# A change to a kernel

A Trainium2 kernel in raw Bass. Each change is traced through the code before it is run; then its result is given, and at the end why.

## The inputs

From the reference program:

~~~python
kernel_name = 'mk_perceiver_d2_seqx_r8_442a14'
~~~

The reference program's inputs, by name, type and shape:

~~~text
x: float32 [64, 32, 512]
ctx_4096: float32 [64, 257, 512]
L0_xattn_Wq: float32 [1536, 512]
L0_xattn_Wk: float32 [384, 512]
L0_xattn_Wv: float32 [384, 512]
L0_xattn_Wo: float32 [512, 1536]
L0_attn_wq: float32 [512, 512]
L0_attn_wk: float32 [512, 128]
L0_attn_wv: float32 [512, 128]
L0_attn_wo: float32 [512, 512]
L0_ffn_weight: float32 [512, 512]
L0_ffn_bias: float32 [512]
L0_ffn_lora_A: float32 [3, 16, 512]
L0_ffn_lora_B: float32 [3, 512, 16]
L0_ffn_lora_start_indices: int32 [4]
L1_xattn_conv_w: float32 [1, 2, 7]
L1_xattn_bn_gamma: float32 [1]
L1_xattn_bn_beta: float32 [1]
L1_attn_w_qkv: float32 [768, 512]
L1_attn_b_qkv: float32 [768]
L1_attn_w_o: float32 [512, 256]
L1_attn_b_o: float32 [512]
L1_ffn_W: float32 [512, 512]
L1_ffn_mask: bool [512, 512]
~~~

## The kernel

This version passes the check below. Parts that the changes do not touch are left out, as marked.

~~~python
from contextlib import ExitStack
import numpy as np
import concourse.bass as bass
from concourse import mybir
F32 = mybir.dt.float32
I32 = mybir.dt.int32
U8 = mybir.dt.uint8
ALU = mybir.AluOpType
ACT = mybir.ActivationFunctionType
AX = mybir.AxisListType
P = 128
B, L, D = 64, 32, 512
CTX = 257
DC = D // P
TB = P // L
NT = B // TB
EPS = 1e-5
KVH, G, HD = 4, 4, 96
KW = KVH * HD
NKT = KW // P
S = CTX + L
TAIL = L + 1
PAIR = 2 * TAIL
TAIL_LOADS = 2 + 2 * TB
XSCALE = 1.0 / float(np.sqrt(np.float32(HD)))
TOPK = 20
GONE = -3.0e38
VH = KW // 2
V_FILLS = ((1, 6), (7, 5), (3, 4), (2,))
# ... lines 30 to 36 stand in the diff
AQ, AKV = AKVH * AG * AD, AKVH * AD
QKH = AKVH * (AG + 1)
ASCALE = 0.25
NLR, BIAS_ROW = 48, 64
EARLY_LOADS, LATE_LOADS = 7, 11
TAPS = 7
EH, EW = 8, 256
def wait(eng, sem, value):
    if not isinstance(value, int) or value > 0:
        eng.wait_ge(sem, value)
def build_program(nc, a):
    ctx = ExitStack()
    with ctx:
        def sb(name, shape, dt=F32):
            return ctx.enter_context(nc.sbuf_tensor(name, shape, dt))
        def sem(name):
            return ctx.enter_context(nc.semaphore(name))
        X = sb("X", [P, NT * D])
        mask = sb("mask", [P, DC, B * L], U8)
        ident = sb("ident", [P, P])
        neghalf = sb("neghalf", [P, 1])
        early = {k: sb(k, shape) for k, shape in (
            ("w_qkv", [P, DC, AQ + 2 * AKV]), ("w_o", [P, AG, D]), ("w_ffn", [P, DC, D]), ("loraA", [P, DC, NLR]),
            ("cos", [P, AD]), ("sin", [P, AD]),
            ("causal", [P, L]),
            ("block16", [P, 4]),
            ("jmask", [P, TB]),
            ("adapter", [NLR, B]),
            ("band", [P, 2, 3 * P]))}
        early_in = sem("early_in")
        square_in = sem("square_in")
        n1 = norm_sems(sem, "n1")
        qkv_filled = sem("l0_qkv_filled")
        ps = ctx.enter_context(nc.psum_tensor("psLane", [P, LANES, 1024], F32))
        def x_tile(t):
            return X[:, bass.ts(t, D)]
        phase_a(nc, a, X, mask, ident, neghalf, x_tile, ps, early, early_in, square_in, n1, qkv_filled)
        phase_rest(nc, a, X, mask, ident, neghalf, x_tile, ps, early, early_in, square_in, n1, qkv_filled)
def phase_a(nc, a, X, mask, ident, neghalf, x_tile, ps, early, early_in, square_in, n1, qkv_filled):
    ctx = ExitStack()
    with ctx:
        def sb(name, shape, dt=F32):
            return ctx.enter_context(nc.sbuf_tensor(name, shape, dt))
        def sem(name):
            return ctx.enter_context(nc.semaphore(name))
        WqT = sb("WqT", [P, DC, NKT * G * P])
        WkT = sb("WkT", [P, DC, KW])
        WvT = sb("WvT", [P, DC, KW])
        WoT = sb("WoT", [P, NKT * G, D])
        clast = sb("clast", [P, DC, B])
        hid = sb("hid", [P, TB, DC, CTX])
        xn = sb("xn", [P, D])
        xnT = sb("xnT", [P, DC, P])
        QT = sb("QT", [HD, KVH, TB, G * L])
        KT = sb("KT", [P, 2, KVH, S])
        V = sb("V", [P, 2, 2, KW])
        spare = [early[k][:].rearrange("p c n -> p (c n)") for k in ("w_ffn", "w_o")]
        vweights = spare[0][:, 0:8 * VH].rearrange("p (i c n) -> p i c n", i=4, c=2)
        vproducts = spare[1][:, 0:7 * VH].rearrange("p (i n) -> p i n", i=7)
        vsums = [spare[i // 2][:, (8 - i // 2) * VH + 2 * P * (i % 2):][:, 0:2 * P].rearrange("p (c n) -> p c n", c=2)
                 for i in range(4)]
        spare_k = early["w_qkv"][:].rearrange("p c n -> p (c n)")
        kweights = spare_k[:, 0:8 * P].rearrange("p (i c n) -> p i c n", i=4, c=2)
        kproducts = spare_k[:, 8 * P:15 * P].rearrange("p (i n) -> p i n", i=7)
        KTtail = spare_k[:, 15 * P:15 * P + KVH * TAILS].rearrange("p (g n) -> p g n", g=KVH)
        xnK = spare_k[:, 15 * P + KVH * TAILS:15 * P + (KVH + DC) * TAILS].rearrange("p (c j n) -> p c j n", c=DC, j=TB)
        Vlat = sb("Vlat", [P, KW])
        Vtail = sb("Vtail", [PAIR, TB, 2, 2 * HD])
        probs = sb("probs", [P, KVH, S])
        probsT = sb("probsT", [P, 2, 2, P])
        probsTail = sb("probsTail", [PAIR, 2, P])
        tails = sb("tails", [P, 2, 2, TAIL])
        unit = sb("unit", [P, 2])
        O = sb("O", [P, KW])
        OT = sb("OT", [P, NKT, G, TB, L])
# ... lines 112 to 146 left out
        wk_in = sem("wk_in")
# ... lines 148 to 155 left out
        kv_evac = sem("kv_evac")
        vweight_step = sem("vweight_step")
        kweight_step = sem("kweight_step")
# ... lines 159 to 161 left out
        vsum_step = sem("vsum_step")
# ... lines 163 to 181 left out
        def kv(t, n):
            if isinstance(t, int) and t == 0 and n < 7:
                return 1 + n
            if isinstance(t, int) and t == -1 and n > 28:
                return 8 + n - 29
            return 6 + 34 * t + n
        def kv_bank(t, n):
            return (kv(t, n) if isinstance(t, int) else n) % 2
# ... lines 190 to 193 left out
        def m_ot(t, j):
            return 6 * t + 1 + j if j < TB - 1 else 6 * (t + 1) - 1 - (1 if isinstance(t, int) and t == NT - 1 else 0)
        def m_proj(t):
            return m_ot(t, TB - 1) + 1
        def m_xt(t):
            return 6 * (t - 1) + 4 if not (isinstance(t, int) and t == 0) else 0
# ... lines 200 to 206 left out
        def _(sp):
# ... lines 208 to 227 left out
            sp.wait_ge(vlast_out, 16)
            def load_tail(t):
                wait(sp, av_done, 16 * t)
                vlast = vlast_dram[bass.ts(t, TB), :].rearrange("(a j) (h n) -> a j h n", a=1, h=2)
                for odd in range(2):
                    at, cols = TAIL * odd, slice(HD * odd, HD * odd + HD)
                    sp.dma_start(Vtail[at:at + 1, :, :, cols], vlast[:, :, :, cols]).then_inc(vtail_in, 16)
                wait(sp, kv_evac, kv(t - 1, 28) + 1)
                for j in range(TB):
                    vlat = Vlat[L * j:L * j + L, :].rearrange("p (h n) -> p h n", h=2)
                    for odd in range(2):
                        at, cols = TAIL * odd + 1, slice(HD * odd, HD * odd + HD)
                        sp.dma_start(Vtail[at:at + L, j, :, cols], vlat[:, :, cols]).then_inc(vtail_in, 16)
            load_tail(0)
            for j in range(2, TB):
                sp.dma_start(hid[:, j, :, 0:CTX], a["ctxT"][j]).then_inc(ctx_in[j], 16)
            sp.dma_start(x_v[:, 1:2], a["x"][:, 1:2]).then_inc(x1_in, 16)
            sp.dma_start(WoT[:], a["WoT"]).then_inc(wo_in, 16)
            sp.dma_start(x_v[:, 2:NT], a["x"][:, 2:NT]).then_inc(x_in, 16)
            def body(t, first, last):
                if last:
                    for k, name in (("loraA", "loraA"),
                                    ("cos", "cos"), ("sin", "sin"), ("causal", "causal"), ("block16", "block16"),
                                    ("jmask", "jmask")):
                        sp.dma_start(early[k][:], a[name]).then_inc(early_in, 16)
                    sp.wait_ge(kt_ready, B)
                    sp.dma_start(early["w_qkv"][:], a["w_qkv0"]).then_inc(early_in, 16)
                    sp.wait_ge(kv_filled, kv(NT - 1, 27) + 1)
                    sp.wait_ge(v_ready, 4 * B)
                    for k, name in (("w_o", "w_o0"), ("w_ffn", "w_ffn0")):
                        sp.dma_start(early[k][:], a[name]).then_inc(square_in, 16)
                    return
                for j in range(TB):
                    sp.wait_ge(kv_filled, kv(t, 7 * j + 6) + 1)
                    sp.wait_ge(topk_step, 8 * (TB * t + j) + 2)
                    sp.dma_start(hid[:, j, :, 0:CTX], a["ctxT"][TB * (t + 1) + j]).then_inc(ctx_in[j], 16)
                load_tail(t + 1)
            over_tiles(sp, body)
        @block.gpsimd
        def _(pool):
            pool.memset(neghalf[:], -0.5).then_inc(zero_done, 1)
            pool.memset(top_last[:], GONE).then_inc(zero_done, 1)
            pool.memset(Vtail[:], 0.0).then_inc(zero_done, 1)
            pool.memset(unit[:], 1.0).then_inc(zero_done, 1)
            pool.wait_ge(zero_done, 4)
            def rstd_of(t):
                wait(pool, xn_ready, t)
                pool.wait_ge(veps_ready, t + 1)
                pool.tensor_tensor(rstd[:], veps[:], neghalf[:], ALU.pow).then_inc(rstd_ready, 1)
            def next_rstd():
                pool.wait_ge(xn_ready, NT)
                norm_rstd(pool, n1, 0, 0, small0, neghalf)
            def gather_tails(t, j, h):
                b = TB * t + j
                pool.wait_ge(exp_done, 4 * b + 2 * h + 2)
                wait(pool, pt_filled, 4 * b + 2 * h - 2)
                own = probs[:, 2 * h:2 * h + 2, 2 * P:S]
                pool.tensor_tensor(tails[:, h], own, unit[:].unsqueeze(2).to_broadcast([P, 2, TAIL]), ALU.mult).then_inc(tails_ready, 1)
            def combine_weights():
                block = lambda k, n: WvT[:, 2 * k:2 * k + 2, VH * n:VH * n + VH]
                for c in range(DC):
                    pool.wait_ge(wv_in[c], 16)
                pool.tensor_tensor(vweights[:, 0], block(0, 1), block(0, 0), ALU.subtract).then_inc(vweight_step, 1)
                pool.tensor_tensor(vweights[:, 2], block(1, 1), block(0, 1), ALU.subtract).then_inc(vweight_step, 1)
                pool.wait_ge(vweight_step, 2)
                pool.tensor_tensor(vweights[:, 1], block(1, 1), vweights[:, 0], ALU.subtract).then_inc(vweight_step, 1)
                pool.wait_ge(vweight_step, 3)
                pool.tensor_tensor(vweights[:, 3], vweights[:, 1], block(1, 0), ALU.subtract).then_inc(vweight_step, 1)
            def combine_k_weights():
                block = lambda k, n: WkT[:, 2 * k:2 * k + 2, P * n:P * n + P]
                pool.wait_ge(wk_in, 16)
                pool.tensor_tensor(kweights[:, 0], block(0, 1), block(0, 0), ALU.subtract).then_inc(kweight_step, 1)
                pool.tensor_tensor(kweights[:, 2], block(1, 1), block(0, 1), ALU.subtract).then_inc(kweight_step, 1)
                pool.wait_ge(kweight_step, 2)
# ... lines 302 to 319 stand in the diff
                pool.wait_ge(kpost_step, 3 * b + 2)
                pool.tensor_tensor(w4, w2, k_product(5), ALU.add).then_inc(kpost_step, 1)
                pool.tensor_tensor(k_block(j, 1, 1), w3, k_product(5), ALU.add).then_inc(k_ready, 1)
            def k_third(t, j):
                b = TB * t + j
                pool.tensor_tensor(k_block(j, 1, 0), w3, k_product(4), ALU.subtract).then_inc(k_ready, 1)
                pool.wait_ge(kpost_step, 3 * b + 3)
                pool.tensor_tensor(k_block(j, 0, 1), w4, k_product(3), ALU.add).then_inc(k_ready, 1)
            def sum_rows(t, j):
                b = TB * t + j
                rows = lambda s, k: hid[:, j, 2 * k:2 * k + 2, P * s:P * s + P]
                pool.wait_ge(ctx_in[j], 16 * (t + 1))
                before = (t, 7 * j - 1) if j else (t - 1, 27)
                if not (isinstance(t, int) and (t, j) == (0, 0)):
                    pool.wait_ge(kv_filled, kv(*before) + 1)
                pool.tensor_tensor(vsums[0], rows(1, 0), rows(1, 1), ALU.add).then_inc(vsum_step, 1)
                pool.tensor_tensor(vsums[2], rows(0, 0), rows(1, 0), ALU.subtract).then_inc(vsum_step, 1)
                pool.wait_ge(vsum_step, 4 * b + 2)
                pool.tensor_tensor(vsums[1], vsums[0], rows(0, 0), ALU.subtract).then_inc(vsum_step, 1)
                pool.wait_ge(vsum_step, 4 * b + 3)
                pool.tensor_tensor(vsums[3], rows(0, 1), vsums[1], ALU.subtract).then_inc(vsum_step, 1)
            at = {n: 2 * f + i for f, fill in enumerate(V_FILLS) for i, n in enumerate(fill)}
            product = lambda n: vproducts[:, at[n], :]
            u2, u3, u4 = product(6), product(7), product(6)
            def v_block(j, s, n):
                return V[:, j % 2, s, VH * n:VH * n + VH]
            def add_first(t, j):
                b = TB * t + j
                pool.wait_ge(kv_evac, kv(t, 7 * j + 3) + 1)
                pool.tensor_tensor(u2, product(1), product(6), ALU.add).then_inc(vpost_step, 1)
                pool.wait_ge(kv_evac, kv(t, 7 * j + 4) + 1)
                pool.wait_ge(vpost_step, 3 * b + 1)
                pool.tensor_tensor(u3, u2, product(7), ALU.add).then_inc(vpost_step, 1)
                pool.wait_ge(vpost_step, 3 * b + 2)
                pool.tensor_tensor(u4, u2, product(5), ALU.add).then_inc(vpost_step, 1)
                wait(pool, av_done, 4 * b - 4)
                pool.tensor_tensor(v_block(j, 1, 1), u3, product(5), ALU.add).then_inc(v_ready, 1)
            def add_second(t, j):
                b = TB * t + j
                pool.wait_ge(kv_evac, kv(t, 7 * j + 5) + 1)
                pool.wait_ge(vpost_step, 3 * b + 3)
                pool.tensor_tensor(v_block(j, 0, 1), u4, product(3), ALU.add).then_inc(v_ready, 1)
                pool.tensor_tensor(v_block(j, 1, 0), u3, product(4), ALU.subtract).then_inc(v_ready, 1)
                pool.wait_ge(kv_evac, kv(t, 7 * j + 6) + 1)
                pool.tensor_tensor(v_block(j, 0, 0), product(1), product(2), ALU.add).then_inc(v_ready, 1)
            def body(t, first, last):
                k_first(t, 0)
                k_second(t, 0)
                k_third(t, 0)
                add_first(t, 0)
                add_second(t, 0)
# ... lines 371 to 386 stand in the diff
                        if not last:
                            sum_rows(t + 1, 0)
                        gather_tails(t, j, 1)
            rstd_of(0)
            combine_weights()
            sum_rows(0, 0)
            combine_k_weights()
            over_tiles(pool, body)
        @block.tensor
        def _(pe):
            def next_bank(t, n):
                wait(pe, kv_evac, kv(t, n) - 1)
                return psKV[:, kv_bank(t, n), :]
            def xt(t):
                pe.wait_ge(xn_ready, t + 1)
                wait(pe, m_evac, m_xt(t))
                for c in range(DC):
                    mm = pe.transpose(psM[:, P * c:P * c + P], xn[:, P * c:P * c + P], ident[:])
                mm.then_inc(m_filled, 1)
            def v_latents(t):
                out = next_bank(t - 1, 28)
                pe.wait_ge(m_evac, m_xt(t) + 1)
                for c in range(DC):
                    mm = pe.matmul(out[:, 0:KW], xnT[:, c, :], WvT[:, c, :], start=(c == 0), stop=(c == DC - 1))
                mm.then_inc(kv_filled, 1)
            def q(t, k):
                out = next_bank(t - 1, kv_q(k))
                for r in range(G):
                    for c in range(DC):
                        w = P * (G * k + r)
                        mm = pe.matmul(out[:, P * r:P * r + P], WqT[:, c, w:w + P], xnT[:, c, :],
                                       start=(c == 0), stop=(c == DC - 1))
                mm.then_inc(kv_filled, 1)
            def k_product(out, j, n):
                columns = lambda s, k: lambda c: hid[:, j, 2 * k + c, P * s:P * s + P]
                summed = lambda i: lambda c: vsums[i][:, c, :]
                block = lambda k, n: lambda c: WkT[:, 2 * k + c, P * n:P * n + P]
                combined = lambda i: lambda c: kweights[:, i, c, :]
                left, right = {1: (block(0, 0), columns(0, 0)), 2: (block(1, 0), columns(0, 1)), 3: (block(1, 1), summed(3)),
                               4: (combined(3), columns(1, 1)), 5: (combined(0), summed(0)), 6: (combined(1), summed(1)),
                               7: (combined(2), summed(2))}[n]
                for c in range(2):
                    mm = pe.matmul(out, left(c), right(c), start=(c == 0), stop=(c == 1))
                return mm
            def k_part(t, j, k):
                out = next_bank(t, 7 * j + k)
# ... lines 433 to 438 stand in the diff
                for i, n in enumerate(K_FILLS[k]):
                    if n == 4 and isinstance(t, int) and (t, j) == (0, 0):
                        pe.wait_ge(kweight_step, 4)
                    if n == 5:
                        pe.wait_ge(vsum_step, sums_made + 1)
                    if n == 6:
                        pe.wait_ge(vsum_step, sums_made + 4)
                    mm = k_product(out[:, P * i:P * i + P], j, n)
                mm.then_inc(kv_filled, 1)
            def k_tail(t, f):
                out = next_bank(t - 1, kv_tail(f))
                pe.wait_ge(m_evac, m_xt(t) + 1)
                for i, k in enumerate(TAIL_FILLS[f]):
                    for c in range(DC):
                        mm = pe.matmul(out[:, TAILS * i:TAILS * i + TAILS], WkT[:, c, P * k:P * k + P],
                                       xnK[:, c].rearrange("p j n -> p (j n)"), start=(c == 0), stop=(c == DC - 1))
                mm.then_inc(kv_filled, 1)
            def v_product(out, j, n):
                rows = lambda s, k: lambda c: hid[:, j, 2 * k + c, P * s:P * s + P]
                summed = lambda i: lambda c: vsums[i][:, c, :]
                block = lambda k, n: lambda c: WvT[:, 2 * k + c, VH * n:VH * n + VH]
                combined = lambda i: lambda c: vweights[:, i, c, :]
                left, right = {1: (rows(0, 0), block(0, 0)), 2: (rows(0, 1), block(1, 0)), 3: (summed(3), block(1, 1)),
                               4: (rows(1, 1), combined(3)), 5: (summed(0), combined(0)), 6: (summed(1), combined(1)),
                               7: (summed(2), combined(2))}[n]
                for c in range(2):
                    mm = pe.matmul(out, left(c), right(c), start=(c == 0), stop=(c == 1))
                return mm
            def v_part(t, j, f):
                out = next_bank(t, 7 * j + 3 + f)
                for i, n in enumerate(V_FILLS[f]):
                    if n == 6:
                        pe.wait_ge(vsum_step, 4 * (TB * t + j) + 4)
                        if isinstance(t, int) and (t, j) == (0, 0):
                            pe.wait_ge(vweight_step, 4)
                    mm = v_product(out[:, VH * i:VH * i + VH], j, n)
                mm.then_inc(kv_filled, 1)
            def scores(t, j, h):
                b = TB * t + j
                wait(pe, exp_done, 4 * b + 2 * h)
                if h == 0:
                    pe.wait_ge(kt_ready, b + 1)
                for g in (2 * h, 2 * h + 1):
                    mm = pe.matmul(psS[:, g % 2, 0:S], QT[:, g, j, :], KT[0:HD, j % 2, g, :], start=True, stop=True)
                mm.then_inc(s_filled, 1)
            def turn_probs(t, j, g):
                at = 4 * (TB * t + j) + g
                pe.wait_ge(exp_done, at + 1)
                wait(pe, pt_evac, at - 1)
                for k in range(2):
                    mm = pe.transpose(psPT[:, g % 2, P * k:P * k + P], probs[:, g, P * k:P * k + P], ident[:])
                if g % 2:
                    pe.wait_ge(tails_ready, 2 * (TB * t + j) + g // 2 + 1)
                    mm = pe.transpose(psPT[0:PAIR, 1, 2 * P:3 * P], tails[:, g // 2].rearrange("p g n -> p (g n)"), ident[:])
                mm.then_inc(pt_filled, 1)
            def values(t, j, g):
                b = TB * t + j
                pe.wait_ge(pt_evac, 4 * b + g + 1)
                if g == 0:
                    pe.wait_ge(v_ready, 4 * b + 4)
                    pe.wait_ge(vtail_in, 16 * TAIL_LOADS * (t + 1))
                    wait(pe, o_evac, b)
                out = psO[:, HD * g:HD * g + HD]
                cols = slice(HD * g, HD * g + HD)
                pe.matmul(out, probsT[:, g % 2, 0, :], V[:, j % 2, 0, cols], start=(g % 2 == 0), stop=False)
                mm = pe.matmul(out, probsT[:, g % 2, 1, :], V[:, j % 2, 1, cols], start=False, stop=False)
                if g % 2:
                    h = g // 2
                    mm = pe.matmul(psO[:, 2 * HD * h:2 * HD * h + 2 * HD], probsTail[:, h, :], Vtail[:, j, h, :],
                                   start=False, stop=True)
                mm.then_inc(av_done, 1)
            def next_turn():
                pe.wait_ge(m_evac, m_ot(NT - 1, TB - 2) + 1)
                norm_turn(pe, n1, 0, 0, xn0, psM, ident)
            def next_qkv():
                pe.wait_ge(kv_evac, kv(NT - 1, 27) + 1)
                pe.wait_ge(n1["xnT"], 1)
                pe.wait_ge(early_in, 16 * EARLY_LOADS)
                self_qkv(pe, psKV[:, 0], psKV[:, 1], xnT, early["w_qkv"]).then_inc(qkv_filled, 1)
            def turn_out(t, j):
                if isinstance(t, int) and (t, j) == (NT - 1, TB - 1):
# ... lines 520 to 545 left out
            def body(t, first, last):
                k_part(t, 0, 0)
                k_part(t, 0, 1)
                if not first:
                    turn_out(t - 1, TB - 1)
                k_part(t, 0, 2)
                for f in range(4):
                    v_part(t, 0, f)
                if first:
                    pe.wait_ge(wq_in, 64)
                    q(0, 0)
                    q(0, 1)
                    k_tail(0, 0)
                    q(0, 2)
                    k_tail(0, 1)
                    pe.wait_ge(kv_evac, kv(-1, kv_tail(1)) + 1)
                else:
                    project(t - 1)
                for j in range(TB):
                    scores(t, j, 0)
                    if j < TB - 1:
                        k_part(t, j + 1, 0)
                        if j:
                            turn_out(t, j - 1)
                        k_part(t, j + 1, 1)
                    else:
                        v_part(t, j, 2)
                        v_part(t, j, 3)
                        turn_out(t, j - 1)
                    turn_probs(t, j, 0)
                    turn_probs(t, j, 1)
                    if j == TB - 1:
                        next_turn() if last else xt(t + 1)
                    scores(t, j, 1)
                    values(t, j, 0)
                    if j < TB - 1:
                        k_part(t, j + 1, 2)
                        values(t, j, 1)
                        if j < TB - 2:
                            v_part(t, j + 1, 0)
                            v_part(t, j + 1, 1)
                            turn_probs(t, j, 2)
                            turn_probs(t, j, 3)
                            v_part(t, j + 1, 2)
                            v_part(t, j + 1, 3)
                        else:
                            turn_probs(t, j, 2)
                            turn_probs(t, j, 3)
                            v_part(t, j + 1, 0)
                            v_part(t, j + 1, 1)
                    else:
                        if not last:
                            v_latents(t + 1)
                        values(t, j, 1)
                        if not last:
                            q(t + 1, 0)
                        turn_probs(t, j, 2)
                        turn_probs(t, j, 3)
                        if last:
                            next_qkv()
                        else:
                            q(t + 1, 1)
                            k_tail(t + 1, 0)
                            q(t + 1, 2)
                            k_tail(t + 1, 1)
                    values(t, j, 2)
                    values(t, j, 3)
                if first:
                    pe.wait_ge(wo_in, 16)
            over_tiles(pe, body)
            turn_out(NT - 1, TB - 1)
            project(NT - 1)
        @block.scalar
        def _(act):
# ... lines 620 to 634 stand in the diff
                act.wait_ge(kv_filled, kv(t - 1, kv_tail(f)) + 1)
                bank = psKV[:, kv_bank(t - 1, kv_tail(f))]
                for i, k in enumerate(TAIL_FILLS[f]):
                    for g, tile, lo, hi, at in PARTS:
                        if tile == k:
                            ins = act.activation(KTtail[at:at + hi - lo, g], bank[lo:hi, TAILS * i:TAILS * i + TAILS], ACT.Copy)
                ins.then_inc(kv_evac, 1)
            def finish_k(t, j):
                b = TB * t + j
                if j == 0:
                    act.wait_ge(kv_evac, kv(t - 1, kv_tail(1)) + 1)
                act.activation(KT[0:HD, j % 2, :, MAIN:S], KTtail[0:HD, :, TAIL * j:TAIL * j + TAIL], ACT.Copy)
                act.wait_ge(k_ready, 4 * b + 4)
                for k in range(2):
                    ins = act.activation(KT[L * k:L * k + L, j % 2, 3, 0:MAIN], KT[HD:P, j % 2, k, 0:MAIN], ACT.Copy)
                ins.then_inc(kt_ready, 1)
            def evac_v(t, j, f):
                act.wait_ge(kv_filled, kv(t, 7 * j + 3 + f) + 1)
                if f == 0:
                    wait(act, v_ready, 4 * (TB * t + j))
                n = len(V_FILLS[f])
                act.activation(vproducts[:, 2 * f:2 * f + n, :].rearrange("p a n -> p (a n)"),
                               psKV[:, kv_bank(t, 7 * j + 3 + f), 0:VH * n], ACT.Copy).then_inc(kv_evac, 1)
            def evac_v_latents(t):
                wait(act, vtail_in, 16 * TAIL_LOADS * t)
                act.wait_ge(kv_filled, kv(t - 1, 28) + 1)
                act.activation(Vlat[:], psKV[:, kv_bank(t - 1, 28), 0:KW], ACT.Copy).then_inc(kv_evac, 1)
            def evac_q(t, k):
                wait(act, s_filled, 2 * TB * t)
                act.wait_ge(kv_filled, kv(t - 1, kv_q(k)) + 1)
                src = psKV[:, kv_bank(t - 1, kv_q(k)), :].rearrange("p (r j q) -> p r j q", r=G, j=TB)
                for g, tile, lo, hi, at in PARTS:
                    if tile == k:
                        ins = act.activation(QT[at:at + hi - lo, g].rearrange("p j (r q) -> p r j q", r=G), src[lo:hi],
                                             ACT.Copy)
                ins.then_inc(kv_evac, 1)
            def exps(t, j, h):
                b = TB * t + j
                act.wait_ge(nmax_ready, 2 * b + h + 1)
                wait(act, pt_filled, 4 * b + 2 * h - 2)
                if h == 0:
                    wait(act, recip_done, b - 1)
                for g in (2 * h, 2 * h + 1):
                    act.activation(probs[:, g, :], psS[:, g % 2, 0:S], ACT.Exp, bias=nmax[:, g:g + 1],
                                   scale=XSCALE, accum_out=rsum[:, j % 2, g:g + 1]).then_inc(exp_done, 1)
            def evac_probs(t, j, g):
                at = 4 * (TB * t + j) + g
                act.wait_ge(pt_filled, at + 1)
                wait(act, av_done, at - 1)
                ins = act.activation(probsT[:, g % 2].rearrange("p a q -> p (a q)"), psPT[:, g % 2, 0:2 * P], ACT.Copy)
                if g % 2:
                    ins = act.activation(probsTail[:, g // 2, :], psPT[0:PAIR, 1, 2 * P:3 * P], ACT.Copy)
                ins.then_inc(pt_evac, 1)
            act.wait_ge(vlast_filled, 1)
            act.activation(O[0:B, :], psS[0:B, 0, 0:KW], ACT.Copy).then_inc(vlast_evac, 1)
            evac_v_latents(0)
            def body(t, first, last):
                for k in range(NKT):
                    evac_k(t, 0, k)
                for f in range(4):
                    evac_v(t, 0, f)
                if first:
                    evac_q(0, 0)
                    evac_q(0, 1)
                    evac_k_tail(0, 0)
                    evac_q(0, 2)
                    evac_k_tail(0, 1)
                finish_k(t, 0)
                for j in range(TB):
                    exps(t, j, 0)
                    if j < TB - 1:
                        evac_k(t, j + 1, 0)
                        evac_k(t, j + 1, 1)
                    else:
                        evac_v(t, j, 2)
                        evac_v(t, j, 3)
                    evac_probs(t, j, 0)
                    evac_probs(t, j, 1)
                    if last and j == TB - 1:
                        act.wait_ge(n1["xt"], 1)
                        act.activation(xnT[:].rearrange("p c q -> p (c q)"), psM, ACT.Copy).then_inc(n1["xnT"], 1)
# ... lines 716 to 735 stand in the diff
                            evac_q(t + 1, 0)
                        evac_probs(t, j, 2)
                        evac_probs(t, j, 3)
                        if not last:
                            evac_q(t + 1, 1)
                            evac_k_tail(t + 1, 0)
                            evac_q(t + 1, 2)
                            evac_k_tail(t + 1, 1)
            over_tiles(act, body)
        @block.vector
        def _(dve):
            def norm_stats(t):
                wait(dve, xn_ready, t)
                if isinstance(t, int) and t == 1:
                    dve.wait_ge(x1_in, 16)
                dve.bn_stats(stats[:], x_tile(t)).then_inc(stats_done, 1)
                dve.wait_ge(stats_done, 2 * t + 1)
                wait(dve, rstd_ready, t)
                dve.memset(gate[:], 0.0)
                dve.bn_aggr(mv[:], stats[:]).then_inc(stats_done, 1)
                dve.wait_ge(stats_done, 2 * t + 2)
                dve.tensor_scalar(veps[:], mv[:, 1:2], EPS, None, ALU.add).then_inc(veps_ready, 1)
            def norm(t):
                dve.wait_ge(rstd_ready, t + 1)
                wait(dve, m_filled, m_xt(t - 1) + 1 if not (isinstance(t, int) and t == 0) else 0)
                dve.tensor_scalar(xn[:], x_tile(t), mv[:, 0:1], rstd[:, 0:1], ALU.subtract, ALU.mult)\
                   .then_inc(xn_ready, 1)
            def next_stats():
                def before():
                    dve.wait_ge(xn_ready, NT)
                    dve.wait_ge(topk_step, 8 * (TB * (NT - 1) + 1) + 2)
                tile_stats(dve, n1, 0, 0, x_tile(0), small0, gate, before)
            def next_rows():
                dve.wait_ge(m_filled, m_xt(NT - 1) + 1)
                norm_rows(dve, n1, 0, 0, x_tile(0), small0, xn0)
            def evac_xt(t):
                if isinstance(t, int) and t == 0:
                    dve.wait_ge(clast_in, 16)
                else:
                    dve.wait_ge(kv_filled, kv(t - 2, kv_tail(1)) + 1)
                dve.wait_ge(m_filled, m_xt(t) + 1)
                dve.tensor_copy(xnT[:].rearrange("p c q -> p (c q)"), psM)
                dve.tensor_copy(xnK[:, :, :, 0], clast[:, :, bass.ts(t, TB)])
                dve.tensor_copy(xnK[:, :, :, 1:TAIL], psM.rearrange("p (c j q) -> p c j q", c=DC, j=TB))\
                   .then_inc(m_evac, 1)
            def row_max(t, j, h):
                b = TB * t + j
                dve.wait_ge(s_filled, 2 * b + h + 1)
                wait(dve, nmax_ready, 2 * b + h)
                dve.tensor_reduce(rmax[:, 2 * h:2 * h + 2], psS[:, :, 0:S], AX.X, ALU.max).then_inc(rmax_done, 1)
                dve.wait_ge(rmax_done, 2 * b + h + 1)
                wait(dve, exp_done, 4 * b + 2 * h - 2)
                dve.tensor_scalar(nmax[:, 2 * h:2 * h + 2], rmax[:, 2 * h:2 * h + 2], -XSCALE, None, ALU.mult)\
                   .then_inc(nmax_ready, 1)
            def evac_out(t, j):
                b = TB * t + j
                dve.wait_ge(exp_done, 4 * b + 4)
                wait(dve, o_evac, b)
                dve.reciprocal(rinv[:], rsum[:, j % 2, :]).then_inc(recip_done, 1)
                dve.wait_ge(recip_done, b + 1)
                dve.wait_ge(av_done, 4 * b + 4)
                if isinstance(t, int) and (t, j) == (0, 0):
                    dve.wait_ge(vlast_out, 16)
                wait(dve, m_filled, m_ot(t, j) if j else m_ot(t, 0) - 1)
                dve.tensor_tensor(O[:].rearrange("p (g d) -> p g d", g=KVH),
                                  psO[:, 0:KW].rearrange("p (g d) -> p g d", g=KVH),
                                  rinv[:].unsqueeze(2).to_broadcast([P, KVH, HD]), ALU.mult).then_inc(o_evac, 1)
            def evac_ot(t, j):
                dve.wait_ge(m_filled, m_ot(t, j) + 1)
                dve.tensor_copy(OT[:, :, :, j, :], psM[:, 0:KW].rearrange("p (k r q) -> p k r q", k=NKT, r=G))\
                   .then_inc(m_evac, 1)
            def add_projected(t):
                dve.wait_ge(m_filled, m_proj(t) + 1)
                dve.tensor_tensor(x_tile(t), x_tile(t), psM[:], ALU.add).then_inc(m_evac, 1)
# ... lines 810 to 970 left out
def over_lanes(eng, slots, starts, stages):
    run = list(stages.values())
    slot = [slots[name] for name in stages]
    order = sorted((k + x, k, n) for n, x in enumerate(slot) for k in range(1 - LANES, LANES) if 0 <= k + x < LANES)
    opening, closing = starts
    first = sorted((opening[t] + x, t, n) for n, x in enumerate(slot) for t in range(2 * LANES) if t + x < 2 * LANES)
    last = sorted((closing[t + LANES - NT] + x, t, n) for n, x in enumerate(slot) for t in range(NT - LANES, NT)
# ... lines 978 to 985 left out
def layer0(nc, a, X, mask, ident, neghalf, x_tile, ps, bufs, early, square_in, n1, qkv_filled, affine, late, late_in):
    posT, Y, lanes, xn, xnT, small, jmask, ones = bufs
    ctx = ExitStack()
    with ctx:
# ... lines 990 to 993 left out
        w_qkv, w_o, w_ffn, loraA, cos, sin, causal, block16, adapter = (
            early[k] for k in ("w_qkv", "w_o", "w_ffn", "loraA", "cos", "sin", "causal", "block16", "adapter"))
# ... lines 996 to 1011 left out
        def after_first(stage):
            return lambda t, u: None if isinstance(t, int) and t == 0 else stage(t, u)
# ... lines 1014 to 1041 left out
        def _(pool):
# ... lines 1043 to 1059 left out
            def first_rstd(t, u):
                norm_rstd(pool, n1, t, u, small, neghalf)
                if isinstance(t, int) and t == 1:
# ... lines 1063 to 1083 left out
        def _(pe):
# ... lines 1085 to 1097 left out
            def scores(t, u):
                pe.wait_ge(s["qt_ready"], t + 1)
                pe.wait_ge(s["kd_ready"], t + 1)
                for j in range(TB):
                    for a in range(2):
                        lo, at = 64 * a, 512 * a + P * j
                        mm = pe.matmul(ps[:, u, at:at + P], QT[lo:lo + 64, u, j], Kd(u)[lo:lo + 64, j],
# ... lines 1105 to 1111 left out
            def values(t, u):
                pe.wait_ge(s["pt_ready"], t + 1)
                w = TB * (AD + 1)
                for g in range(AKVH):
                    at = 512 * (g // 4) + w * (g % 4)
                    mm = pe.matmul(ps[:, u, at:at + w], pT(u)[:, P * g:P * g + P], Vd[:, u, g], start=True, stop=True)
# ... lines 1118 to 1123 left out
            def project(t, u):
                pe.wait_ge(s["ot_ready"], t + 1)
                if isinstance(t, int) and t == 0:
# ... lines 1127 to 1138 left out
            def lora_up(t, u):
                if isinstance(t, int) and t == 0:
# ... lines 1141 to 1150 left out
        def _(act):
# ... lines 1152 to 1156 left out
            def spread_v(t, u):
                if isinstance(t, int) and t < 2:
# ... lines 1159 to 1191 left out
        def _(dve):
# ... lines 1193 to 1240 left out
            def lora_mask(t, u):
                dve.wait_ge(s["lora_filled"], t + 1)
                if isinstance(t, int) and t == 0:
# ... lines 1244 to 1277 left out
def mix_gates(nc, neghalf, ps, Y, ones, blend, band, affine, late, late_in):
    ctx = ExitStack()
    with ctx:
# ... lines 1281 to 1299 left out
        def _(pe):
            pe.wait_ge(mean_step, 2)
            for o in range(DC):
                pairs = [(i, ch) for i in (o - 1, o, o + 1) if 0 <= i < DC for ch in range(2)]
                for n, (i, ch) in enumerate(pairs):
                    at = P * (o - i + 1)
                    mm = pe.matmul(conv[:, 2 * B * o:2 * B * (o + 1)], band[:, ch, at:at + P],
# ... lines 1307 to 1358 left out
def layer1(nc, a, X, mask, ident, neghalf, x_tile, ps, bufs, blend, late):
    posT, Y, lanes, xn, xnT, small, jmask, ones = bufs
    ctx = ExitStack()
    with ctx:
# ... lines 1363 to 1366 left out
        w_qkv, w_o, w_ffn, b_qk, b_v, b_o, keep = (
            late[k] for k in ("w_qkv", "w_o", "w_ffn", "b_qk", "b_v", "b_o", "keep"))
# ... lines 1369 to 1388 left out
        def _(sp):
            def store(t, u):
                sp.wait_ge(s["ffn_added"], t + 1)
                if isinstance(t, int):
# ... lines 1393 to 1419 left out
        def _(pe):
# ... lines 1421 to 1443 left out
            def values(t, u):
                pe.wait_ge(s["pt_ready"], t + 1)
                pe.wait_ge(s["v_ready"], t + 1)
                for h in range(EH):
                    n, at = h // 4, L * (h % 4)
                    mm = pe.matmul(high(u)[at:at + L, P * n:P * n + P], V[:, u, L * h:L * h + L],
                                   pT(u)[:, P * h:P * h + P], start=True, stop=True, tile_position=(0, at))
# ... lines 1451 to 1635 left out
~~~

## The check

Each version is built for the chip and then run in the instruction-level simulator with its race detector on. The run must end, and the outputs must be finite and agree with the reference within bounds. A version can fail by a data race, a semaphore race, a deadlock, NaN or inf, wrong values, a read of memory that it has not written, or a refusal by the build. The simulator fills memory that was never written with NaN and refuses most reads of bytes that still belong to an earlier tile.

## Change 1, to the kernel above

~~~diff
--- before.py
+++ after.py
@@ -30,7 +30,7 @@
 K_ROWS = [(0, 0, 96), (3, 0, 32), (1, 0, 96), (3, 32, 64), (2, 0, 96), (3, 64, 96)]
 PARTS = [(0, 0, 0, 96, 0), (3, 0, 96, 128, 0), (1, 1, 0, 96, 0), (3, 1, 96, 128, 32), (2, 2, 0, 96, 0), (3, 2, 96, 128, 64)]
 MAIN, TAILS = 2 * P, TB * TAIL
-K_FILLS = ((), (1, 2, 4, 5), (6, 7, 3))
+K_FILLS = ((1, 2, 5, 4), (6, 7, 3), ())
 TAIL_FILLS = ((0, 1), (2,))
 LANES = 4
 AKVH, AG, AD = 8, 4, 16
@@ -302,18 +302,18 @@
                 pool.tensor_tensor(kweights[:, 1], block(1, 1), kweights[:, 0], ALU.subtract).then_inc(kweight_step, 1)
                 pool.wait_ge(kweight_step, 3)
                 pool.tensor_tensor(kweights[:, 3], kweights[:, 1], block(1, 0), ALU.subtract).then_inc(kweight_step, 1)
-            k_at = {n: 4 * (f - 1) + i for f, fill in enumerate(K_FILLS) for i, n in enumerate(fill)}
+            k_at = {n: 4 * f + i for f, fill in enumerate(K_FILLS) for i, n in enumerate(fill)}
             k_product = lambda n: kproducts[:, k_at[n], :]
             w2, w3, w4 = k_product(6), k_product(7), k_product(6)
             def k_block(j, s, n):
                 return KT[:, j % 2, n, P * s:P * s + P]
             def k_first(t, j):
-                pool.wait_ge(kv_evac, kv(t, 7 * j + 1) + 1)
+                pool.wait_ge(kv_evac, kv(t, 7 * j) + 1)
                 wait(pool, s_filled, 2 * (TB * t + j) - 2)
                 pool.tensor_tensor(k_block(j, 0, 0), k_product(1), k_product(2), ALU.add).then_inc(k_ready, 1)
             def k_second(t, j):
                 b = TB * t + j
-                pool.wait_ge(kv_evac, kv(t, 7 * j + 2) + 1)
+                pool.wait_ge(kv_evac, kv(t, 7 * j + 1) + 1)
                 pool.tensor_tensor(w2, k_product(1), k_product(6), ALU.add).then_inc(kpost_step, 1)
                 pool.wait_ge(kpost_step, 3 * b + 1)
                 pool.tensor_tensor(w3, w2, k_product(7), ALU.add).then_inc(kpost_step, 1)
@@ -371,16 +371,16 @@
                 for j in range(TB):
                     if j < TB - 1:
                         sum_rows(t, j + 1)
+                        if j:
+                            add_second(t, j)
                         gather_tails(t, j, 0)
                         k_first(t, j + 1)
+                        k_second(t, j + 1)
+                        k_third(t, j + 1)
                         if j == 1:
                             next_rstd() if last else rstd_of(t + 1)
-                        k_second(t, j + 1)
                         gather_tails(t, j, 1)
-                        k_third(t, j + 1)
                         add_first(t, j + 1)
-                        if j < TB - 2:
-                            add_second(t, j + 1)
                     else:
                         gather_tails(t, j, 0)
                         add_second(t, j)
@@ -433,6 +433,7 @@
                 sums_made = 4 * (TB * t + j)
                 if k == 0:
                     pe.wait_ge(ctx_in[j], 16 * (t + 1))
+                if k == 2:
                     for c in range(DC):
                         mm = pe.matmul(out[:, 0:MAIN], WkT[:, c, 2 * P:3 * P], hid[:, j, c, 0:MAIN],
                                        start=(c == 0), stop=(c == DC - 1))
@@ -620,15 +621,15 @@
             def evac_k(t, j, k):
                 act.wait_ge(kv_filled, kv(t, 7 * j + k) + 1)
                 bank = psKV[:, kv_bank(t, 7 * j + k)]
-                if k == 0:
+                if k == 2:
                     wait(act, s_filled, 2 * (TB * t + j) - 2)
                     for g, tile, lo, hi, at in PARTS:
                         if tile == 2:
                             ins = act.activation(KT[at:at + hi - lo, j % 2, g, 0:MAIN], bank[lo:hi, 0:MAIN], ACT.Copy)
                 else:
-                    if k == 1:
+                    if k == 0:
                         wait(act, k_ready, 4 * (TB * t + j))
-                    at, n = 4 * (k - 1), len(K_FILLS[k])
+                    at, n = 4 * k, len(K_FILLS[k])
                     ins = act.activation(kproducts[:, at:at + n].rearrange("p a n -> p (a n)"), bank[:, 0:P * n], ACT.Copy)
                 ins.then_inc(kv_evac, 1)
             def evac_k_tail(t, f):
@@ -716,20 +717,20 @@
                     exps(t, j, 1)
                     if j < TB - 2:
                         evac_k(t, j + 1, 2)
+                        finish_k(t, j + 1)
                         evac_v(t, j + 1, 0)
                         evac_v(t, j + 1, 1)
                         evac_probs(t, j, 2)
                         evac_probs(t, j, 3)
-                        finish_k(t, j + 1)
                         evac_v(t, j + 1, 2)
                         evac_v(t, j + 1, 3)
                     elif j == TB - 2:
                         evac_k(t, j + 1, 2)
+                        finish_k(t, j + 1)
                         evac_probs(t, j, 2)
                         evac_probs(t, j, 3)
                         evac_v(t, j + 1, 0)
                         evac_v(t, j + 1, 1)
-                        finish_k(t, j + 1)
                     else:
                         if not last:
                             evac_v_latents(t + 1)
~~~

### Trace

1. Hunks, in order.
   - `K_FILLS` becomes `((1, 2, 5, 4), (6, 7, 3), ())`. The products move from fills 1 and 2 to 0 and 1, and 5 now precedes 4.
   - `k_at` loses its `f - 1`. `k_first` and `k_second` wait for `kv_evac` one fill earlier.
   - The pool body moves `k_second`/`k_third` ahead of `gather_tails(t, j, 1)`, and `add_second` into the next trip after `sum_rows`.
   - `k_part` moves the direct tile-2 product (WkT columns 256:384) from k == 0 to k == 2.
   - `evac_k` is renumbered the same way for `KT` and `kproducts`.
   - The scalar body moves `finish_k(t, j + 1)` up, directly behind `evac_k(t, j + 1, 2)`.

2. Index map. Products get 1:0, 2:1, 5:2, 4:3, 6:4, 7:5, 3:6. `evac_k` writes `kproducts[:, 0:4]` for k=0 (512 columns, one 2 KiB bank) and 4:7 for k=1. `spare_k[:, 8 * P:15 * P]` holds seven slots. The PE fill writes position i at `out[:, P * i:...]`, in the same order. Slots and readers agree by number, including w2 and w4 on slot 4.

3. For k == 2 the loop over `K_FILLS[2]` is empty, so `mm` comes from the direct product and `mm.then_inc(kv_filled, 1)` has an instruction to attach to. For k == 0, `mm` comes from product 4. One increment per fill stays, so the `kv(...)` counts hold.

4. Are product operands ready in the first fill? Take t=0, j=0, `sums_made` = 0. The fill order is now 1, 2, 5, 4.
   - Products 1 and 2 read `WkT` and `hid`. `pe.wait_ge(ctx_in[j], 16 * (t + 1))` covers `hid`; where the PE waits on `wk_in` is in omitted lines.
   - n=5 runs `pe.wait_ge(vsum_step, 1)` and then reads `combined(0)`, which is `kweights[:, 0]`, with `summed(0)`.
   - n=4 comes only after that, with `pe.wait_ge(kweight_step, 4)`.
   Under the old order (1, 2, 4, 5), the n=4 wait stood before the product-5 matmuls on the same queue. It now stands behind them.

5. Does `vsum_step >= 1` cover the write of `kweights[:, 0]`? The Pool prologue is `rstd_of(0)`, `combine_weights()`, `sum_rows(0, 0)`, `combine_k_weights()`. The first `vsum_step` increment comes from `vsums[0]`. After it Pool still issues `vsums[2]`, waits for 2, writes `vsums[1]`, waits for 3, writes `vsums[3]`, waits for `wk_in`, and only then issues the `kweights[:, 0]` subtract with `kweight_step`. The increment therefore precedes the write and orders nothing about it. The engines run their own streams and meet only through semaphores, as the Trainium skill's architecture overview states.

6. Could another printed wait close this? `next_bank(0, 0)` waits for `kv_evac` of kv(0,0)-1 = 0, which is no wait. Product 5 otherwise needs only `ctx_in[0]` and `vsum_step`. Even a PE wait on `wk_in` would only match what Pool waits for before it starts the subtract. `early["w_qkv"]`, which holds `kweights`, has no earlier printed write. The read of `kweights[:, 0]` by the PE and its write by Pool are unordered, and the usual schedule puts the read several Pool instructions early.

7. Later trips: at (0,1) and beyond, the PE queue has already passed the `kweight_step` wait in fill (0,0,0), so `kweights` are complete. Product 5 waits for 4b+1 and product 6 for 4b+4, matching `sum_rows`. Only the first fill is exposed.

8. Does needing sums in fill 0 create a cycle? At j=1, `k_part(t, 2, 0)` needs `sum_rows(t, 2)`, which waits for `kv_filled` at kv(t,13)+1. That is `v_part(t, 1, 3)`, issued by the PE in trip j=0. It sits behind `turn_probs(t, 0, 3)`, which needs `gather_tails(t, 0, 1)`, earlier on Pool. For the next tile, `sum_rows(t + 1, 0)` waits for `v_part(t, 3, 3)`, issued at the start of PE trip 3. No cycle appears.

9. Moved `finish_k(t, 1)` waits for `k_ready` 4b+4 from `k_third(t, 1)`. On Pool that sits behind `gather_tails(t, 0, 0)`, needing `exp_done` 2 for b=0, and behind fill 1's evacuation; both precede `finish_k` on ScalarE. `s_filled` 2b-2 for the new batch is scores of the previous one, issued before `k_part(t, 1, 2)`. Progress is possible without `gather_tails(t, 0, 1)`.

10. Moved `add_second(t, 1)` in trip j=1 needs `evac_v(t, 1, 3)`, the end of ScalarE trip 0. That needs `evac_probs(t, 0, 3)`, hence `gather_tails(t, 0, 1)`, already issued. `evac_v(t, 2, 0)` waits for `v_ready` 4b with b=2, i.e. 8, met by that `add_second`. For j=3 the call remains in the else branch, so each batch still gets four `v_ready` increments.

11. Reuse of `kproducts`: k=0 waits for `k_ready` 4b, after which every reader of the last batch has completed. Its final read is the slot-6 read in `k_third`, covered by the fourth increment. The direct tile-2 write into `KT` keeps its `s_filled` guard, now in k == 2.

12. Ranking: the moved queues appear live and the slots match. The fault is the swap of 5 ahead of 4, which leaves the first product-5 matmuls reading `kweights[:, 0]` with no ordering against Pool's subtract. The bytes would likely be unwritten, so an unwritten read is a secondary symptom, but the unordered pair itself should be what the race detector reports first. The forecast is a data race in `k_part(0, 0, 0)`.

Verdict before the run: it fails with a data race (chance of passing: 4 in 100).

### Result

The version failed with a data race.

~~~text
RaceCondition: Single-core race (core 0)
WRITE(w_qkv) without proper synchronization with prior op READ(w_qkv) which is PE instruction #19, but this WRITE is only synchronized with PE instructions through #0.
Prior Instruction I-970 :  PE Matmult wait:S[vsum_step]>=1 out=[dt.float32@psLane_set+768:[[4096, 128], [1, 128]]] in=[dt.float32@w_ffn_set+1536:[[2048, 128], [1, 128]], dt.float32@w_qkv_set:[[3072, 128], [1, 128]]] start_tensor_calc=True stop_tensor_calc=False tile_size=(128, 128) tile_position=(0, 0) 
Current Instruction I-257 :  PL TensorTensor wait:S[wk_in]>=16 out=[dt.float32@w_qkv_set:[[3072, 128], [1, 256]]] in=[dt.float32@WkT_set+128:[[1536, 128], [384, 2], [1, 128]], dt.float32@WkT_set:[[1536, 128], [384, 2], [1, 128]]] op=AluOpType.subtract  update:S[kweight_step]++1
Prior Instruction Traceback:
  File 
~~~

## Trying a fix

Steps 4 to 6 found it: PE instruction #19 (I-970), product 5, reads `kweights[:, 0]` in w_qkv after only `vsum_step` >= 1, and Pool's I-257 writes it. The existing `kweight_step` wait must precede product 5; moving its guard keeps the new fill order.

~~~diff
--- before.py
+++ after.py
@@ -439,5 +439,5 @@
                                        start=(c == 0), stop=(c == DC - 1))
                 for i, n in enumerate(K_FILLS[k]):
-                    if n == 4 and isinstance(t, int) and (t, j) == (0, 0):
+                    if n == 5 and isinstance(t, int) and (t, j) == (0, 0):
                         pe.wait_ge(kweight_step, 4)
                     if n == 5:
~~~

With the guard at n == 5, the PE waits for all four `kweight_step` increments before its first read of `kweights`, and product 4 follows on the same queue. Pool reaches those increments without any `kv_filled` wait, since `sum_rows(0, 0)` skips it, so no cycle arises. No count or slot changes. The remaining risk is a second fault among the moved Pool and ScalarE calls or in left-out lines; the printed waits appear to cover them. Chance of passing: 88 in 100.

The patched version passed the check.

The run confirms that the moved guard removes the race and that no further fault shows in the simulator; the patched version was not run on a chip. It cures the fault and keeps the new fill order and queue moves. Product 5 waits for all four subtracts though it reads only the first combined weight, as queue order made it do before the change.

## Why change 1 failed

The rule is in the Trainium skill's architecture overview: engines run independently and meet only through semaphores. A count tells of what its producer finished before that increment, not of its later writes. Before the change, the product 4 wait covered product 5 by queue order. A chip would be harmed too, since the matmul could take weights not yet computed. No chip run is shown.

The trace in hindsight. The forecast was right, by the right cause. Steps 4 to 6 decided it. Step 9 is false where it says "`s_filled` 2b-2 for the new batch is scores of the previous one". Each batch adds two, so 2b-2 means scores through batch b-2, the last user of that `j % 2` half; for b=1 it is 0. Its conclusion of progress survives. Step 1 is also false where it says that `k_second` moves ahead of `gather_tails(t, j, 1)`: it already stood there, and moves only ahead of the `rstd_of`/`next_rstd` call, while `k_third` is the one that passes `gather_tails(t, j, 1)`. This does not touch the fault. Step 6 is too wide where it says that `early["w_qkv"]` has no earlier printed write: `evac_xt` writes `xnK` in the same tensor, but in other columns than `kweights`, so the unordered pair stands. Step 4 left the tensor engine's `wk_in` wait to omitted lines, and step 6 showed that it would not matter. The patched version keeps the moved queues and passes, which bears out the conclusions of steps 8 to 11 for the simulator. The unwritten read in step 12 was not reported in a run.

To carry over. When products within a fill are reordered, check each semaphore wait that hangs on one product for other products that relied on it by queue order. Of the producer's own work, a wait on another of its semaphores covers only what was complete by the increment awaited.
